# A change to a kernel

A Trainium2 kernel in raw Bass. Each change is traced through the code before it is run; then its result is given, and at the end why.

## The inputs

From the reference program:

~~~python
kernel_name = 'mk_flamingo_gated_d1_seqx_r8_191c3a'
~~~

The reference program's inputs, by name, type and shape:

~~~text
x: float32 [64, 128, 128]
ctx_1024: float32 [64, 77, 128]
g_xattn: float32 [1]
g_ffn: float32 [1]
L0_xattn_wq: float32 [128, 128]
L0_xattn_wk: float32 [128, 128]
L0_xattn_wv: float32 [128, 128]
L0_ffn_Wr: float32 [128, 8]
L0_ffn_br: float32 [8]
L0_ffn_W1: float32 [8, 128, 256]
L0_ffn_b1: float32 [8, 256]
L0_ffn_W2: float32 [8, 256, 128]
L0_ffn_b2: float32 [8, 128]
~~~

## The kernel

This version passes the check below. Parts that the changes do not touch are left out, as marked.

~~~python
from contextlib import ExitStack
import concourse.bass as bass
from concourse import mybir
ALU = mybir.AluOpType
ACT = mybir.ActivationFunctionType
AXIS_X = mybir.AxisListType.X
F32 = mybir.dt.float32
BF16 = mybir.dt.bfloat16
U32 = mybir.dt.uint32
I32 = mybir.dt.int32
EPS = 1e-5
CHUNKS = (8, 12, 12, 12, 12)
DENSE = 8
MAX_LAG = 8
SCORE_LAG = 13
OUT_LAG = 14
ROUTER_LAG = 20
def upper(ap):
    return ap.bitcast(BF16).rearrange("p (n t) -> p n t", t=2)[:, :, 1]
def clip(n, top):
    return max(0, min(n, top))
def flamingo_kernel(nc, x, ctx_t, g_xattn, g_ffn, w_att_t, w_router, b_router, w1, b1, w2, b2, out):
    B, S, D = x.shape
    NG, _, KEYS4 = ctx_t.shape
    NB = B // NG
    KEYS = KEYS4 // NB
    HEADS, DEPTH = 16, D // 16
    PER = 4
    HG = HEADS // PER
    ROWS = 128 // PER
    E = w_router.shape[1]
    HID = w1.shape[1] // E
    HC = HID // 128
    VW = DEPTH + 1
    WIDE = NB * S
    SCALE = 1.0 / float(DEPTH) ** 0.5
    assert S == 128 and D == 128 and NB == 4 and E == 8
    NC = len(CHUNKS)
    SEQ0 = [sum(CHUNKS[:c]) for c in range(NC)]
    QUADS = [(2 * n + 8) // 4 for n in CHUNKS]
    TILES = [4 * q for q in QUADS]
    QUAD0 = [sum(QUADS[:c]) for c in range(NC)]
    NQ = sum(QUADS)
    NMAX, TMAX = max(CHUNKS), max(TILES)
    SB, G0 = sum(CHUNKS), sum(CHUNKS) // NB
    assert SB + DENSE == B and all(n % NB == 0 for n in CHUNKS) and DENSE == 2 * NB
    CHUNK_OF = [c for c, n in enumerate(CHUNKS + (DENSE,)) for _ in range(n)]
    SEQ0.append(SB)
    CHUNK_OF_QUAD = [c for c in range(NC) for _ in range(QUADS[c])]
    LAST_ATT = B + OUT_LAG
    ROUTED = [SEQ0[c] + CHUNKS[c] - NB + ROUTER_LAG for c in range(NC)]
    RANKED = [t + 2 for t in ROUTED]
    PLACED = [t + 5 for t in ROUTED]
    SCATTER_AT, QUAD_AT, ADD_AT = [], [], []
    t = 0
    while len(ADD_AT) < SB:
        late = t >= LAST_ATT
        for _ in range(3 if late else 2):
            last = QUAD0[CHUNK_OF[len(ADD_AT)]] + QUADS[CHUNK_OF[len(ADD_AT)]] - 1 if len(ADD_AT) < SB else NQ
            if len(SCATTER_AT) < SB and PLACED[CHUNK_OF[len(SCATTER_AT)]] < t:
                SCATTER_AT.append(t)
            elif len(QUAD_AT) > last and QUAD_AT[last] + 3 <= t:
                ADD_AT.append(t)
        if len(QUAD_AT) < NQ and t not in RANKED:
            c = CHUNK_OF_QUAD[len(QUAD_AT)]
            whole = SEQ0[c] + CHUNKS[c]
            if len(SCATTER_AT) >= whole and SCATTER_AT[whole - 1] + (2 if late else 4) <= t:
                QUAD_AT.append(t)
        t += 1
    GATHERED = [ADD_AT[b // NB * NB + NB - 1] for b in range(SB)]
    SUM_AT = [GATHERED[b] + (2 if GATHERED[b] >= LAST_ATT else 4 + b % NB // 2) for b in range(SB)]
    assert SUM_AT == sorted(SUM_AT)
    GATED_ALL = B - NB + ROUTER_LAG
    DENSE_AT = []
    t = GATED_ALL + 1
    while len(DENSE_AT) < DENSE // NB * E:
        DENSE_AT.append(t)
        t += 2 if t < QUAD_AT[-1] else 1
    STORE_AT = [SUM_AT[NB * g + NB - 1] + 2 for g in range(G0)] + [DENSE_AT[E - 1] + 2, DENSE_AT[2 * E - 1] + 2]
    SLOTS = max(STORE_AT) + 1
    with ExitStack() as stack:
        def sb(name, shape, dt=F32):
            return stack.enter_context(nc.sbuf_tensor(name, shape, dt))
        def sem(name):
            return stack.enter_context(nc.semaphore(name))
# ... lines 86 to 90 left out
        w1_lo = sb("w1_lo", [128, E * HID], BF16)
        w2_sb = sb("w2_sb", [128, E * HC * D])
        wr_sb = sb("wr_sb", [128, E])
        br_sb = sb("br_sb", [128, E])
        b1_cols = sb("b1_cols", [128, E * HC])
        b2_split = sb("b2_split", [96, E * HID], BF16)
        ones_b = sb("ones_b", [96, 128], BF16)
# ... lines 98 to 106 left out
        upto_one = sb("upto_one", [128, E, E])
        tile_rows = sb("tile_rows", [128, NMAX])
        tile_no = sb("tile_no", [128, TMAX])
        xs_all = sb("xs_all", [128, B, D])
# ... lines 111 to 127 left out
        o_rden = sb("o_rden", [128, HEADS])
        o_norm = sb("o_norm", [128, HEADS, DEPTH])
        stats2 = sb("stats2", [128, 6])
        mv2 = [sb(f"mv2_{i}", [128, NB, 2]) for i in range(2)]
        ve2 = [sb(f"ve2_{i}", [128, NB]) for i in range(2)]
        rstd2 = [sb(f"rstd2_{i}", [128, NB]) for i in range(2)]
        xn2 = sb("xn2", [128, NB, D])
        xT2 = sb("xT2", [128, WIDE])
        rows = [sb(f"rows{i}", [128, NMAX, 2 * D], BF16) for i in range(2)]
        logits = sb("logits", [128, NMAX, E])
        best = [sb(f"best{k}", [128, NMAX]) for k in range(2)]
        is_best = [sb(f"is_best{k}", [128, NMAX, E]) for k in range(2)]
        ranked = [sb(f"ranked{k}", [128, NMAX, E]) for k in range(2)]
        rank_no = [sb(f"rank_no{k}", [128, NMAX]) for k in range(2)]
        chosen = [sb(f"chosen{k}", [128, NMAX, E]) for k in range(2)]
        masked = sb("masked", [128, NMAX, E])
        both = sb("both", [128, NMAX + 1, E], BF16)
        gap = sb("gap", [128, NMAX])
        gap_exp = sb("gap_exp", [128, NMAX])
        gap_one = sb("gap_one", [128, NMAX])
        gap_inv = sb("gap_inv", [128, NMAX])
        gate = [[sb(f"gate{k}_{i}", [128, NMAX]) for i in range(4)] for k in range(2)]
        gate_all = sb("gate_all", [128, DENSE, E])
        more_rows = sb("more_rows", [128, E, NMAX])
        n_tiles = sb("n_tiles", [128, E])
        tile_end_parts = sb("tile_end_parts", [128, E, E])
        tile_end = sb("tile_end", [128, E])
        row0 = sb("row0", [128, E])
        place = sb("place", [128, NMAX, E])
        placed = [sb(f"placed{k}", [128, NMAX, E]) for k in range(2)]
        at_f = [sb(f"at_f{k}", [128, NMAX]) for k in range(2)]
        at = [[sb(f"at{k}_{i}", [128, NMAX], U32) for i in range(4)] for k in range(2)]
        past = sb("past", [128, TMAX, E])
        past_sum = sb("past_sum", [128, TMAX])
        tile_w = [sb(f"tile_w{i}", [128, TMAX], I32) for i in range(2)]
        tile_b = [sb(f"tile_b{i}", [128, TMAX], I32) for i in range(2)]
        xsT = [sb(f"xsT{i}", [128, 2, 512], BF16) for i in range(3)]
        hidden = sb("hidden", [128, 4, 2, HC, 128])
        ys = [sb(f"ys{i}", [128, 4, D]) for i in range(2)]
        back = [sb(f"back{k}", [128, 16, D]) for k in range(2)]
        dense_rows = q_hl
        dense_hidden = [q_st[i][:].rearrange("p h n -> p (h n)").bitcast(F32).rearrange("p (m n) -> p m n", m=HC)
                        for i in range(2)]
        q_dram = [nc.dram_tensor(f"q_dram{i}", [128, 4, WIDE], BF16).ap() for i in range(2)]
        k_dram = [nc.dram_tensor(f"k_dram{i}", [ROWS, 4, HG, KEYS4], BF16).ap() for i in range(2)]
        nm_dram = [nc.dram_tensor(f"nm_dram{i}", [128 // 2, S], BF16).ap() for i in range(2)]
        xs_dram = [nc.dram_tensor(f"xs_dram{i}", [TMAX * 128, 2 * D], BF16).ap() for i in range(2)]
        ys_dram = [nc.dram_tensor(f"ys_dram{i}", [TMAX * 128, D], F32).ap() for i in range(2)]
        flat = "p a b -> p (a b)"
        b2_rows, b2_rest = (back[k][:].rearrange(flat)[0:96, 0:E * D] for k in range(2))
        def bank(name):
            return stack.enter_context(nc.psum_tensor(name, [128, 512], F32))
# ... lines 180 to 187 left out
        def per(name, n):
            return [sem(f"{name}{i}") for i in range(n)]
        s_wa, s_gin, s_w = sem("attention_weights_loaded"), sem("gates_loaded"), sem("expert_weights_loaded")
        s_bias = sem("biases_loaded")
# ... lines 192 to 195 left out
        s_gall = sem("gates_of_all_experts_step")
        p_dhid, p_dy = sem("pe_dense_hidden"), sem("pe_dense_y")
        s_x = per("x_loaded", NG)
        s_ctx = per("ctx_loaded", 2)
# ... lines 200 to 202 left out
        s_clear = per("rows_of_tiles_cleared", 2)
        s_scat = per("rows_scattered", NC)
        s_xs = per("tiles_loaded", 3)
        s_yst = per("outputs_stored", 2)
# ... lines 207 to 218 left out
        s_rt, s_gexp, s_place = sem("routing_step"), sem("gap_exp_made"), sem("places_of_experts_made")
        s_relu, s_ys, s_half, s_sum = sem("hidden_made"), sem("ys_made"), sem("first_output_added"), sem("second_output_added")
        p_k, p_xT1, p_q, p_v, p_nm = (sem("pe_" + n) for n in ("k", "xT1", "q", "v", "max_turned"))
        p_max, p_st, p_pv, p_oT = (sem("pe_" + n) for n in ("max_scores", "scores", "values", "o_turned"))
        p_xT2, p_rt, p_rank, p_hid, p_y = (sem("pe_" + n) for n in ("xT2", "router", "ranks", "hidden", "y"))
        CHOSEN, BOTH, GATED, ROUTE = 12, 14, 18, 33
        FILLS = 12
        SIZES = CHUNKS + (DENSE,)
        def active(s):
            return 0 <= s < B
        def group_on(g):
            return 0 <= g < NG
        def place_of(b):
            c = CHUNK_OF[b]
            return c, b - SEQ0[c]
        def quads_at(s):
            return [q for q in range(NQ) if QUAD_AT[q] == s]
        def quads_before(s):
            return len([q for q in range(NQ) if QUAD_AT[q] < s])
        def ranks_before(s):
            return len([c for c in range(NC) if RANKED[c] < s])
        def max_to(b, h):
            return (max_bank, score_bank[0], score_bank[1], y_bank)[h] if b < NB else max_bank
        def dense_before(s):
            return len([n for n in range(len(DENSE_AT)) if DENSE_AT[n] < s])
        def two_banks(q):
            return QUAD_AT[q] >= GATED_ALL
        def dense_at(s):
            return [n for n in range(len(DENSE_AT)) if DENSE_AT[n] == s]
        def slots(slot):
            for t in range(SLOTS):
                slot(t)
        block = stack.enter_context(nc.Block())
        @block.sync
        def _(sp):
            x_g = x.rearrange("(g i) s d -> g s i d", i=NB)
            out_g = out.rearrange("(g i) s d -> g s i d", i=NB)
            def load_x(g):
                sp.dma_start(xs_all[:, NB * g:NB * (g + 1), :], x_g[g]).then_inc(s_x[g], 16)
            def load_ctx(g):
                if g >= 2:
                    sp.wait_ge(p_v, g - 1)
                sp.dma_start(ctx_in[g % 2][:], ctx_t[g]).then_inc(s_ctx[g % 2], 16)
            def store_k(g):
                sp.wait_ge(s_klo, g + 1)
                if g >= 2:
                    sp.wait_ge(s_kst[(g - 2) % 3], 16 * PER * ((g - 2) // 3 + 1))
                for t, half in ((0, 0), (2, 0), (1, 1)):
                    sp.dma_start(k_dram[g % 2][:, t, :, :].rearrange("p h n -> h p n"), k_hl[g % 2][:, half, :]
                                 ).then_inc(s_kw[g % 2], 16)
# ... lines 269 to 282 left out
            def store_q(g):
                sp.wait_ge(s_qlo, g + 1)
                if g >= 2:
                    sp.wait_ge(s_qst[(g - 2) % 3], 16 * ((g - 2) // 3 + 1))
                sp.dma_start(q_dram[g % 2][:, 0:2, :], q_hl[g % 2][:, 0:1, :].to_broadcast(
                    [128, 2, WIDE])).then_inc(s_qw[g % 2], 16)
                sp.dma_start(q_dram[g % 2][:, 2, :], q_hl[g % 2][:, 1, :]).then_inc(s_qw[g % 2], 16)
            def stack_q(g):
                sp.wait_ge(s_qw[g % 2], 32 * (g // 2 + 1))
                if g >= 3:
                    sp.wait_ge(p_st, HG * NB * (g - 2))
                sp.dma_start(q_st[g % 3][:], q_dram[g % 2].rearrange("(h p) t n -> (p t) h n", h=HG)
                             ).then_inc(s_qst[g % 3], 16)
            def store_max(g, half):
                sp.wait_ge(s_nmT, 2 * g + half + 1)
                sp.dma_start(nm_dram[half], nmT[:]).then_inc(s_nw[half], 16)
            def stack_max(g, half):
                sp.wait_ge(s_nw[half], 16 * (g + 1))
                sp.dma_start(q_st[g % 3][3::16, :, half * 2 * S:(half + 1) * 2 * S],
                             nm_dram[half].rearrange("(a h i) q -> a h (i q)", a=2 * PER, h=HG)).then_inc(s_nst[half][g % 3], 16)
            def load_tiles(q):
                c = CHUNK_OF_QUAD[q]
                sp.wait_ge(s_scat[c], 32 * CHUNKS[c])
                if q >= 3:
                    sp.wait_ge(p_hid, 2 * (q - 2))
                first = 512 * (q - QUAD0[c])
                for h in range(2):
                    sp.dma_start(xsT[q % 3][:, h, :], xs_dram[c % 2][first:first + 512, h * D:(h + 1) * D],
                                 transpose=True).then_inc(s_xs[q % 3], 16)
            def store_out(g):
                if g < G0:
                    sp.wait_ge(s_sum, NB * (g + 1))
                else:
                    sp.wait_ge(s_dsum, NB * E * (g - G0 + 1))
                sp.dma_start(out_g[g], xs_all[:, NB * g:NB * (g + 1), :]).then_inc(s_out, 16)
# ... lines 318 to 352 left out
        def _(pe):
            mm = nc.tensor.matmul
            def seq_cut(b, width):
                return slice((b % NB) * width, (b % NB + 1) * width)
            def project_k(g):
                pe.wait_ge(s_ctx[g % 2], 16 * (g // 2 + 1))
                if g >= 4:
                    pe.wait_ge(s_xT2, clip(g - 3, NG))
                elif g >= 1:
                    pe.wait_ge(s_v, g)
                mm(group_bank[:, 0:KEYS4], wk_sb, ctx_in[g % 2][:], start=True, stop=True).then_inc(p_k, 1)
            def turn_x1(g):
                pe.wait_ge(s_klo, g + 1)
                pe.wait_ge(s_xn1, NB * (g + 1))
                for i in range(NB):
                    last = nc.tensor.transpose(group_bank[:, i * S:(i + 1) * S], xn1[:, i, :], ident[:])
                last.then_inc(p_xT1, 1)
            def project_q(g):
                pe.wait_ge(s_xT1, g + 1)
                mm(group_bank[:], wq_sb, xT1[:], start=True, stop=True).then_inc(p_q, 1)
            def project_v(g):
                pe.wait_ge(s_qlo, g + 1)
                for i in range(NB):
                    last = mm(group_bank[0:KEYS, i * D:(i + 1) * D], ctx_in[g % 2][:, i * KEYS:(i + 1) * KEYS], wv_sb,
                              start=True, stop=True, skip_group_check=True)
                last.then_inc(p_v, 1)
            def turn_x2(g):
                pe.wait_ge(s_v, clip(g + 4, NG))
                if g + 4 > NG:
                    pe.wait_ge(s_xT2, g)
                pe.wait_ge(s_xn2, NB * (g + 1))
                for i in range(NB):
                    last = nc.tensor.transpose(group_bank[:, i * S:(i + 1) * S], xn2[:, i, :], ident[:])
                last.then_inc(p_xT2, 1)
# ... lines 387 to 399 left out
            def turn_max(g, half):
                pe.wait_ge(s_nm, 2 * (2 * g + half + 1))
                b = NB * (g + 2) + 2 * half + 1 - OUT_LAG
                if active(b):
                    pe.wait_ge(s_onorm, b + 1)
                nc.tensor.transpose(o_bank[:].bitcast(BF16)[0:64, 0:S], nm_hl[:].rearrange("p j t c -> p (j t c)"),
                                    ident_b[:]).then_inc(p_nm, 1)
            def scores(b, h):
                g = b // NB
                if b % NB == 0 and h == 0:
                    pe.wait_ge(s_nst[0][g % 3], 16 * (g // 3 + 1))
                if b % NB == 2 and h == 0:
                    pe.wait_ge(s_nst[1][g % 3], 16 * (g // 3 + 1))
                if HG * b + h >= 2:
                    pe.wait_ge(s_exp, HG * b + h - 1)
                for j in range(PER):
                    last = mm(score_bank[h % 2][0:KEYS, j * S:(j + 1) * S], k_st[g % 3][:, h, b % NB, j, :],
                              q_st[g % 3][:, h, seq_cut(b, S)], start=True, stop=True, skip_group_check=True)
                last.then_inc(p_st, 1)
# ... lines 419 to 431 left out
            def turn_o(b, t):
                pe.wait_ge(s_oT, b + 1)
                if t % NB == 0 and group_on(t // NB - 3):
                    pe.wait_ge(s_nmT, 2 * (t // NB - 2))
                if t % NB == 2 and group_on(t // NB - 2):
                    pe.wait_ge(s_nmT, 2 * (t // NB - 2) + 1)
                if b:
                    pe.wait_ge(s_onorm, b)
                for h in range(HG):
                    last = nc.tensor.transpose(o_bank[:, h * S:(h + 1) * S], oT[:, h * S:(h + 1) * S], ident[:])
                last.then_inc(p_oT, 1)
            def route(g, t):
                if g == 0:
                    pe.wait_ge(s_bias, 16 * 3)
                pe.wait_ge(s_max, clip(HG * (t - MAX_LAG) + 2, HG * B))
                if g:
                    pe.wait_ge(s_logit, g)
                pe.wait_ge(s_xT2, g + 1)
                for i in range(NB):
                    last = mm(max_bank[:, router_out][:, i * E:(i + 1) * E], xT2[:, i * S:(i + 1) * S], wr_sb[:],
                              start=True, stop=True, skip_group_check=True)
                last.then_inc(p_rt, 1)
            def ranks(c):
                n = CHUNKS[c]
                pe.wait_ge(s_rt, ROUTE * c + BOTH)
                if quads_before(RANKED[c]):
                    pe.wait_ge(s_ys, quads_before(RANKED[c]))
                o = y_bank[:, 0:(n + 1) * E]
                mm(o, before_b[:], both[:, 0:n + 1, :].rearrange("p n e -> p (n e)"), start=True, stop=False,
                   skip_group_check=True)
                for k in range(n):
                    last = mm(o[:, (k + 1) * E:], ones_sq[:], both[:, k:k + 1, :].to_broadcast([128, n - k, E]),
                              start=False, stop=(k == n - 1), skip_group_check=True)
                last.then_inc(p_rank, 1)
            held = {}
            def name_weights(q):
                c = CHUNK_OF_QUAD[q]
                at_tile = 4 * (q - QUAD0[c])
                if at_tile == 0:
                    pe.wait_ge(s_rt, ROUTE * (c + 1))
                _, held[q] = nc.values_load_multi_w_load_instructions(
                    tile_w[c % 2][0:1, at_tile:at_tile + 4], engines=[mybir.EngineType.PE], min_val=0,
                    max_val=(E - 1) * HID, skip_runtime_bounds_check_because="DVE clamps the expert's number to 0..7")
            def hidden_part(q, half):
# ... lines 476 to 490 left out
                for t in range(2 * half, 2 * half + 2):
                    w = held[q][t]
                    cut = slice(t * 128, (t + 1) * 128)
                    for m in range(HC):
# ... lines 495 to 498 left out
                        last = mm(o, w_hi[:, at_w], tiles[:, 1, cut], start=False, stop=True, skip_group_check=True)
                last.then_inc(p_hid, 1)
            def rows_out(q):
                pe.wait_ge(s_relu, 2 * q + 2)
# ... lines 503 to 515 left out
            def dense_units(n):
# ... lines 517 to 521 left out
                if n:
                    pe.wait_ge(s_drelu, HC * n)
                w_hi = upper(w1_sb[:])
                for m in range(HC):
# ... lines 526 to 530 left out
                    mm(score_bank[m][:], w_hi[:, cut], dense_rows[g % 2][:, 1, :], start=False, stop=True,
                       skip_group_check=True).then_inc(p_dhid, 1)
            def dense_out(n):
                e = n % E
                to = (oT_bank, o_bank)[n % 2]
                pe.wait_ge(s_drelu, HC * (n + 1))
                if n == 0:
                    pe.wait_ge(s_oT, B)
# ... lines 539 to 543 left out
                for i in range(NB):
                    o = to[:, i * D:(i + 1) * D]
                    mm(o, ones_b[:], b2_split[:, e * HID:e * HID + D], start=True, stop=False, skip_group_check=True)
                    for m in range(HC):
                        last = mm(o, dense_hidden[n % 2][:, m, i * S:(i + 1) * S],
                                  w2_sb[:, (e * HC + m) * D:(e * HC + m + 1) * D], start=False, stop=(m == HC - 1),
                                  skip_group_check=True)
                last.then_inc(p_dy, 1)
            def slot(t):
                u, r = t // NB, t % NB
# ... lines 554 to 613 left out
        def _(act):
            copy = nc.scalar.copy
            def clear_k(i):
                copy(k_st[i][:].rearrange("p h i j k -> p (h i) (j k)"), zeros_b[:, None, 0:KEYS4].to_broadcast(
                    [128, HG * NB, KEYS4])).then_inc(s_kzero, 1)
            def turned_max(g, half):
                k = 2 * g + half
                act.wait_ge(p_nm, k + 1)
                if k:
                    act.wait_ge(s_nw[(k - 1) % 2], 16 * ((k - 1) // 2 + 1))
                copy(nmT[:], o_bank[:].bitcast(BF16)[0:64, 0:S]).then_inc(s_nmT, 1)
            def output_rows(b):
                act.wait_ge(p_pv, HG * (b + 1))
                if b:
                    act.wait_ge(p_oT, b)
                copy(oT[:], oT_bank[:]).then_inc(s_oT, 1)
            def exp_scores(b, h):
                act.wait_ge(p_st, HG * b + h + 1)
                if b:
                    act.wait_ge(p_pv, HG * (b - 1) + h + 1)
                nc.scalar.activation(probs[h][:], score_bank[h % 2][0:KEYS, :], ACT.Exp, scale=SCALE).then_inc(s_exp, 1)
            def k_high(g):
                act.wait_ge(p_k, g + 1)
                if g >= 2:
                    act.wait_ge(s_kw[g % 2], 48 * (g // 2))
                copy(k_hl[g % 2][:, 0, :], group_bank[:, 0:KEYS4]).then_inc(s_khi, 1)
            def q_high(g):
                act.wait_ge(p_q, g + 1)
                if g >= 2:
                    act.wait_ge(s_qw[g % 2], 32 * (g // 2))
                copy(q_hl[g % 2][:, 0, :], group_bank[:]).then_inc(s_qhi, 1)
            def turned_x1(g):
                act.wait_ge(p_xT1, g + 1)
                if g:
                    act.wait_ge(p_q, g)
                copy(xT1[:], group_bank[:]).then_inc(s_xT1, 1)
            def v_columns(g):
                act.wait_ge(p_v, g + 1)
                if g == 0:
                    act.wait_ge(s_fill, FILLS)
                if g >= 3:
                    act.wait_ge(p_pv, HG * NB * (g - 2))
                copy(v_cols[g % 3][:, :, :, 0:DEPTH], group_bank[0:KEYS, :].rearrange(
                    "p (i h d) -> p i h d", i=NB, h=HEADS)).then_inc(s_v, 1)
            def turned_x2(g):
                act.wait_ge(p_xT2, g + 1)
                if g:
                    act.wait_ge(p_rt, g)
                copy(xT2[:], group_bank[:]).then_inc(s_xT2, 1)
            def rows_high(g):
                c, i = place_of(NB * g)
                act.wait_ge(s_xn2, NB * (g + 1))
                if i == 0 and c < 2:
                    act.wait_ge(s_b2s, 5)
                if i == 0 and c >= 2:
                    act.wait_ge(s_scat[c - 2], 32 * CHUNKS[c - 2])
                copy(rows[c % 2][:, i:i + NB, 0:D], xn2[:]).then_inc(s_rhi, 1)
            held = {}
            def name_biases(q):
                c = CHUNK_OF_QUAD[q]
                at_tile = 4 * (q - QUAD0[c])
                if at_tile == 0:
                    act.wait_ge(s_rt, ROUTE * (c + 1))
                if q == 0:
                    act.wait_ge(s_b1c, 16)
                _, held[q] = nc.values_load_multi_w_load_instructions(
                    tile_b[c % 2][0:1, at_tile:at_tile + 4], engines=[mybir.EngineType.Activation], min_val=0,
                    max_val=(E - 1) * HC, skip_runtime_bounds_check_because="DVE clamps the expert's number to 0..7")
            def relu(q, half):
                k = 2 * q + half
                act.wait_ge(p_hid, k + 1)
                if q >= 2:
                    act.wait_ge(p_y, q - 1)
# ... lines 687 to 694 left out
            def outputs(q):
                act.wait_ge(p_y, q + 1)
                if q >= 2:
                    act.wait_ge(s_yst[q % 2], 16 * (q // 2))
                copy(ys[q % 2][:].rearrange("p t d -> p (t d)"), y_bank[:]).then_inc(s_ys, 1)
            def store_y(q):
                c = CHUNK_OF_QUAD[q]
                act.wait_ge(s_ys, q + 1)
                if q == QUAD0[c] and c >= 2:
                    for g in range(SEQ0[c - 2] // NB, SEQ0[c - 1] // NB):
                        act.wait_ge(s_back[g], 16 * 2 * NB)
                first = 512 * (q - QUAD0[c])
                act.dma_start(ys_dram[c % 2][first:first + 512, :].rearrange(
                    "(t p) w -> p t w", p=128), ys[q % 2][:]).then_inc(s_yst[q % 2], 16)
            def gap_exponent(c):
                n = SIZES[c]
                act.wait_ge(s_rt, ROUTE * c + CHOSEN)
                nc.scalar.activation(gap_exp[:, 0:n], gap[:, 0:n], ACT.Exp).then_inc(s_gexp, 1)
            def b2_part(k):
                halves = b2_split[:].rearrange("p (e t d) -> p e t d", e=E, t=2)[:, :, 0, :]
                r = slice(32 * k, 32 * k + 1)
                part = (upper(b2_rows[r, :]), upper(b2_rest[r, :]), b2_rows[r, :])[k]
                act.wait_ge(s_fill, FILLS)
                act.wait_ge(s_b2s, 2)
                copy(halves[r], part.rearrange("p (e d) -> p e d", e=E)).then_inc(s_b2s, 1)
            def dense_rows_high(g):
                act.wait_ge(s_xT2, g + 1)
                act.wait_ge(s_qw[g % 2], 32 * (NG // 2))
                copy(dense_rows[g % 2][:, 0, :], xT2[:]).then_inc(s_dhi, 1)
            def dense_relu(n):
                for m in range(HC):
                    j = (n % E) * HC + m
                    act.wait_ge(p_dhid, HC * n + m + 1)
                    if n >= 2:
                        act.wait_ge(p_dy, n - 1)
                    if n == 0 and m == 0:
                        act.wait_ge(s_b1c, 16)
                    nc.scalar.activation(dense_hidden[n % 2][:, m, :], score_bank[m][:], ACT.Relu,
                                         bias=b1_cols[:, j:j + 1]).then_inc(s_drelu, 1)
# ... lines 734 to 819 left out
        def _(dve):
            V = nc.vector
            def stats1_of(b):
                dve.wait_ge(s_x[b // NB], 16)
                if b:
                    dve.wait_ge(s_mv1, b)
                V.bn_stats(stats1[:], xs_all[:, b, :]).then_inc(s_bn1, 1)
            def mean_var1(b):
                g, i = b // NB, b % NB
                dve.wait_ge(s_bn1, b + 1)
                if i == 0 and g >= 2:
                    dve.wait_ge(s_xn1, NB * (g - 1))
                V.bn_aggr(mv1[g % 2][:, i, :], stats1[:]).then_inc(s_mv1, 1)
            def var_eps1(g):
                dve.wait_ge(s_mv1, NB * (g + 1))
                if g >= 2:
                    dve.wait_ge(s_rstd1, g - 1)
                V.tensor_scalar_add(ve1[g % 2][:], mv1[g % 2][:, :, 1], EPS).then_inc(s_ve1, 1)
            def normed1(g):
                dve.wait_ge(s_rstd1, g + 1)
                if g:
                    dve.wait_ge(p_xT1, g)
                for i in range(NB):
                    V.tensor_scalar(xn1[:, i, :], xs_all[:, NB * g + i, :], mv1[g % 2][:, i, 0:1],
                                    rstd1[g % 2][:, i:i + 1], ALU.subtract, ALU.mult).then_inc(s_xn1, 1)
            def stats2_of(b):
                dve.wait_ge(s_x1, b + 1)
                if b:
                    dve.wait_ge(s_mv2, b)
                V.bn_stats(stats2[:], xs_all[:, b, :]).then_inc(s_bn2, 1)
            def mean_var2(b):
                g, i = b // NB, b % NB
                dve.wait_ge(s_bn2, b + 1)
                if i == 0 and g >= 2:
                    dve.wait_ge(s_xn2, NB * (g - 1))
                V.bn_aggr(mv2[g % 2][:, i, :], stats2[:]).then_inc(s_mv2, 1)
            def var_eps2(g):
                dve.wait_ge(s_mv2, NB * (g + 1))
                if g >= 2:
                    dve.wait_ge(s_rstd2, g - 1)
                V.tensor_scalar_add(ve2[g % 2][:], mv2[g % 2][:, :, 1], EPS).then_inc(s_ve2, 1)
            def normed2(g):
                dve.wait_ge(s_rstd2, g + 1)
                if g:
                    dve.wait_ge(p_xT2, g)
                    dve.wait_ge(s_rlo, clip(g, G0))
                for i in range(NB):
                    V.tensor_scalar(xn2[:, i, :], xs_all[:, NB * g + i, :], mv2[g % 2][:, i, 0:1],
                                    rstd2[g % 2][:, i:i + 1], ALU.subtract, ALU.mult).then_inc(s_xn2, 1)
            def rows_low(g):
                c, i = place_of(NB * g)
                dve.wait_ge(s_rhi, g + 1)
                V.tensor_tensor(rows[c % 2][:, i:i + NB, D:2 * D], xn2[:], rows[c % 2][:, i:i + NB, 0:D],
                                ALU.subtract).then_inc(s_rlo, 1)
            def k_low(g):
                dve.wait_ge(s_khi, g + 1)
                V.tensor_tensor(k_hl[g % 2][:, 1, :], group_bank[:, 0:KEYS4], k_hl[g % 2][:, 0, :],
                                ALU.subtract).then_inc(s_klo, 1)
            def q_low(g):
                dve.wait_ge(s_qhi, g + 1)
                V.tensor_tensor(q_hl[g % 2][:, 1, :], group_bank[:], q_hl[g % 2][:, 0, :],
                                ALU.subtract).then_inc(s_qlo, 1)
            def head_max(b, h):
                g, i = b // NB, b % NB
                dve.wait_ge(p_max, HG * b + h + 1)
                if i % 2 == 0 and h == 0 and g:
                    dve.wait_ge(s_nm, 2 * (2 * g - 1 + i // 2))
                V.tensor_reduce(neg_max[:, i // 2, :, h, i % 2], max_to(b, h)[:, 0:PER * KEYS].rearrange(
                    "p (j k) -> p j k", j=PER), AXIS_X, ALU.max, negate=True).then_inc(s_max, 1)
            def max_halves(g, half):
                maxes = neg_max[:, half].rearrange("p j h i -> p (j h i)")
                hi = upper(maxes).rearrange("p (j c) -> p j c", j=PER)
                dve.wait_ge(s_max, HG * (NB * g + 2 * half + 2))
                if 2 * g + half:
                    dve.wait_ge(p_nm, 2 * g + half)
                V.tensor_copy(nm_hl[:, :, 0, :], hi).then_inc(s_nm, 1)
                V.tensor_tensor(nm_hl[:, :, 1, :], maxes.rearrange("p (j c) -> p j c", j=PER), hi,
                                ALU.subtract).then_inc(s_nm, 1)
            def heads_normed(b):
                heads = o_bank[:].rearrange("p (h v) -> p h v", h=HEADS)
                dve.wait_ge(p_oT, b + 1)
                if b:
                    dve.wait_ge(s_onorm, b)
                V.reciprocal(o_rden[:], heads[:, :, DEPTH]).then_inc(s_rden, 1)
                dve.wait_ge(s_rden, b + 1)
                if b:
                    dve.wait_ge(s_x1, b)
                V.tensor_tensor(o_norm[:], heads[:, :, 0:DEPTH], o_rden[:].unsqueeze(2).to_broadcast(
                    [128, HEADS, DEPTH]), ALU.mult).then_inc(s_onorm, 1)
            def add_attention(b):
                if b == 0:
                    dve.wait_ge(s_tanh, 1)
                dve.wait_ge(s_xn1, NB * (b // NB + 1))
                dve.wait_ge(s_onorm, b + 1)
                V.scalar_tensor_tensor(out=xs_all[:, b, :], in0=o_norm[:].rearrange("p h d -> p (h d)"),
                                       scalar=tanh_g[:, 0:1], in1=xs_all[:, b, :], op0=ALU.mult,
                                       op1=ALU.add).then_inc(s_x1, 1)
            def make_logits(g):
                c, i = place_of(NB * g)
                dve.wait_ge(p_rt, g + 1)
                if i == 0 and c:
                    dve.wait_ge(s_rt, ROUTE * (c - 1) + 6)
                V.tensor_tensor(logits[:, i:i + NB, :], max_bank[:, router_out].rearrange("p (i e) -> p i e", i=NB),
                                br_sb[:, None, :].to_broadcast([128, NB, E]), ALU.add).then_inc(s_logit, 1)
            def choose(c, k):
                n, r = SIZES[c], ROUTE * c + 6 * k
                cube = [128, n, E]
                values = (logits if k == 0 else masked)[:, 0:n, :]
                if k == 0:
                    dve.wait_ge(s_logit, (SEQ0[c] + n) // NB)
                    dve.wait_ge(s_fill, FILLS)
                if r:
                    dve.wait_ge(s_rt, r)
                V.tensor_reduce(best[k][:, 0:n], values, AXIS_X, ALU.max).then_inc(s_rt, 1)
                dve.wait_ge(s_rt, r + 1)
                V.tensor_tensor(is_best[k][:, 0:n, :], values, best[k][:, 0:n].unsqueeze(2).to_broadcast(cube),
                                ALU.is_equal).then_inc(s_rt, 1)
                dve.wait_ge(s_rt, r + 2)
                V.tensor_tensor(ranked[k][:, 0:n, :], is_best[k][:, 0:n, :],
                                countdown[:, None, :].to_broadcast(cube), ALU.mult).then_inc(s_rt, 1)
                dve.wait_ge(s_rt, r + 3)
                V.tensor_reduce(rank_no[k][:, 0:n], ranked[k][:, 0:n, :], AXIS_X, ALU.max).then_inc(s_rt, 1)
                dve.wait_ge(s_rt, r + 4)
                V.tensor_tensor(chosen[k][:, 0:n, :], ranked[k][:, 0:n, :],
                                rank_no[k][:, 0:n].unsqueeze(2).to_broadcast(cube), ALU.is_equal).then_inc(s_rt, 1)
                dve.wait_ge(s_rt, r + 5)
                if k == 0:
                    V.scalar_tensor_tensor(out=masked[:, 0:n, :], in0=chosen[0][:, 0:n, :], scalar=-3.0e38,
                                           in1=values, op0=ALU.mult, op1=ALU.add).then_inc(s_rt, 1)
                else:
                    V.tensor_tensor(gap[:, 0:n], best[1][:, 0:n], best[0][:, 0:n], ALU.subtract).then_inc(s_rt, 1)
            def choose_both(c):
                n, r = CHUNKS[c], ROUTE * c + CHOSEN
                if c:
                    dve.wait_ge(p_rank, c)
                V.memset(both[:, n, :], 0.0).then_inc(s_rt, 1)
                dve.wait_ge(s_rt, r + 1)
                V.tensor_tensor(both[:, 0:n, :], chosen[0][:, 0:n, :], chosen[1][:, 0:n, :], ALU.add).then_inc(s_rt, 1)
            def make_gates(c):
                n, r = SIZES[c], ROUTE * c + (BOTH if c < NC else CHOSEN)
                first, second = gate[0][c % 4][:, 0:n], gate[1][c % 4][:, 0:n]
                dve.wait_ge(s_gexp, c + 1)
                V.tensor_scalar_add(gap_one[:, 0:n], gap_exp[:, 0:n], 1.0).then_inc(s_rt, 1)
                dve.wait_ge(s_rt, r + 1)
                V.reciprocal(gap_inv[:, 0:n], gap_one[:, 0:n]).then_inc(s_rt, 1)
                dve.wait_ge(s_rt, r + 2)
                if c >= 4:
                    dve.wait_ge(s_sum, SEQ0[c - 3])
                V.tensor_scalar(first, gap_inv[:, 0:n], tanh_g[:, 1:2], None, ALU.mult).then_inc(s_rt, 1)
                dve.wait_ge(s_rt, r + 3)
                V.tensor_tensor(second, first, gap_exp[:, 0:n], ALU.mult).then_inc(s_rt, 1)
            def gates_of_all():
                first, second = (gate[k][NC % 4][:, 0:DENSE].unsqueeze(2).to_broadcast([128, DENSE, E]) for k in range(2))
                dve.wait_ge(s_rt, ROUTE * NC + CHOSEN + 4)
                V.tensor_tensor(placed[0][:, 0:DENSE, :], chosen[0][:, 0:DENSE, :], first, ALU.mult).then_inc(s_gall, 1)
                V.tensor_tensor(placed[1][:, 0:DENSE, :], chosen[1][:, 0:DENSE, :], second, ALU.mult).then_inc(s_gall, 1)
                dve.wait_ge(s_gall, 2)
                V.tensor_tensor(gate_all[:], placed[0][:, 0:DENSE, :], placed[1][:, 0:DENSE, :], ALU.add).then_inc(s_gall, 1)
            def dense_rows_low(g):
                dve.wait_ge(s_dhi, g - G0 + 1)
                V.tensor_tensor(dense_rows[g % 2][:, 1, :], xT2[:], dense_rows[g % 2][:, 0, :],
                                ALU.subtract).then_inc(s_dlo, 1)
            def dense_add(n):
                g, e = G0 + n // E, n % E
                y = (oT_bank, o_bank)[n % 2]
                dve.wait_ge(p_dy, n + 1)
                if n == 0:
                    dve.wait_ge(s_gall, 3)
                if e == 0:
                    dve.wait_ge(s_xn2, NB * (g + 1))
                else:
                    dve.wait_ge(s_dsum, NB * n)
                for i in range(NB):
                    to = xs_all[:, NB * g + i, :]
                    V.scalar_tensor_tensor(out=to, in0=y[:, i * D:(i + 1) * D],
                                           scalar=gate_all[:, NB * g + i - SB, e:e + 1], in1=to, op0=ALU.mult,
                                           op1=ALU.add).then_inc(s_dsum, 1)
            def count_tiles(c):
                n, r = CHUNKS[c], ROUTE * c + GATED
                ranks = y_bank[:, 0:(n + 1) * E].rearrange("p (n e) -> p n e", e=E)
                dve.wait_ge(p_rank, c + 1)
                dve.wait_ge(s_rt, r)
                V.tensor_tensor(more_rows[:, :, 0:n], ranks[:, n, :].unsqueeze(2).to_broadcast([128, E, n]),
                                tile_rows[:, None, 0:n].to_broadcast([128, E, n]), ALU.is_gt).then_inc(s_rt, 1)
                dve.wait_ge(s_rt, r + 1)
                V.tensor_reduce(n_tiles[:], more_rows[:, :, 0:n], AXIS_X, ALU.add).then_inc(s_rt, 1)
                dve.wait_ge(s_rt, r + 2)
                V.tensor_tensor(tile_end_parts[:], upto[:], n_tiles[:, None, :].to_broadcast([128, E, E]),
                                ALU.mult).then_inc(s_rt, 1)
                dve.wait_ge(s_rt, r + 3)
# ... lines 1010 to 1012 left out
                dve.wait_ge(s_rt, r + 5)
                V.scalar_tensor_tensor(out=place[:, 0:n, :], in0=row0[:, None, :].to_broadcast([128, n, E]),
                                       scalar=128.0, in1=ranks[:, 0:n, :], op0=ALU.mult,
                                       op1=ALU.add).then_inc(s_place, 1)
            def find_places(c, k):
                n, r = CHUNKS[c], ROUTE * c + GATED + 5 + 3 * k
                if k == 0:
                    dve.wait_ge(s_place, c + 1)
                V.tensor_tensor(placed[k][:, 0:n, :], chosen[k][:, 0:n, :], place[:, 0:n, :], ALU.mult).then_inc(s_rt, 1)
                dve.wait_ge(s_rt, r + 1)
                V.tensor_reduce(at_f[k][:, 0:n], placed[k][:, 0:n, :], AXIS_X, ALU.add).then_inc(s_rt, 1)
                dve.wait_ge(s_rt, r + 2)
                if c >= 4:
                    for g in range(SEQ0[c - 4] // NB, SEQ0[c - 3] // NB):
                        dve.wait_ge(s_back[g], 16 * 2 * NB)
                V.tensor_copy(at[k][c % 4][:, 0:n], at_f[k][:, 0:n]).then_inc(s_rt, 1)
            def name_experts(c):
                T, r = TILES[c], ROUTE * c + GATED + 11
                V.tensor_tensor(past[:, 0:T, :], tile_no[:, 0:T].unsqueeze(2).to_broadcast([128, T, E]),
                                tile_end[:, None, :].to_broadcast([128, T, E]), ALU.is_ge).then_inc(s_rt, 1)
                dve.wait_ge(s_rt, r + 1)
                V.tensor_reduce(past_sum[:, 0:T], past[:, 0:T, :], AXIS_X, ALU.add).then_inc(s_rt, 1)
                dve.wait_ge(s_rt, r + 2)
                if c >= 2:
                    dve.wait_ge(p_hid, 2 * QUAD0[c - 1])
                if c >= 2:
                    dve.wait_ge(s_relu, 2 * QUAD0[c - 1])
                V.tensor_scalar(tile_b[c % 2][:, 0:T], past_sum[:, 0:T], E - 1.0, float(HC), ALU.min,
                                ALU.mult).then_inc(s_rt, 1)
                V.tensor_scalar(tile_w[c % 2][:, 0:T], past_sum[:, 0:T], E - 1.0, float(HID), ALU.min,
                                ALU.mult).then_inc(s_rt, 1)
            def add_experts(b):
                g = b // NB
                c, i = place_of(b)
                to = xs_all[:, b, :]
                dve.wait_ge(s_back[g], 16 * 2 * NB)
                dve.wait_ge(s_rt, ROUTE * c + GATED)
                V.scalar_tensor_tensor(out=to, in0=back[0][:, b % 16, :], scalar=gate[0][c % 4][:, i:i + 1], in1=to,
                                       op0=ALU.mult, op1=ALU.add).then_inc(s_half, 1)
                dve.wait_ge(s_half, b + 1)
                V.scalar_tensor_tensor(out=to, in0=back[1][:, b % 16, :], scalar=gate[1][c % 4][:, i:i + 1], in1=to,
                                       op0=ALU.mult, op1=ALU.add).then_inc(s_sum, 1)
            def split_experts(part):
                half = slice(part * (E * HID // 2), (part + 1) * (E * HID // 2))
                dve.wait_ge(s_w, 16 * 8)
                V.tensor_tensor(w1_lo[:, half], w1_sb[:, half], upper(w1_sb[:])[:, half],
                                ALU.subtract).then_inc(s_wlo, 1)
            def routing_step(c, step):
                if step == 0:
                    choose(c, 0)
                if step == 1:
                    choose(c, 1)
                    choose_both(c)
                if step == 2:
                    make_gates(c)
                if step == 3:
                    count_tiles(c)
                if step == 4:
                    find_places(c, 0)
                    find_places(c, 1)
                if step == 5:
                    name_experts(c)
            def slot(t):
# ... lines 1076 to 1106 left out
                for b in range(SB):
                    if SUM_AT[b] == t:
                        add_experts(b)
                for n in dense_at(t - 1):
                    dense_add(n)
                if active(mx):
# ... lines 1113 to 1121 left out
                if t in (33, 34):
                    split_experts(t - 33)
                for c in range(NC):
                    if ROUTED[c] <= t <= PLACED[c]:
                        routing_step(c, t - ROUTED[c])
                if t == GATED_ALL:
                    choose(NC, 0)
                    choose(NC, 1)
                    make_gates(NC)
                    gates_of_all()
            V.memset(zeros_b[:], 0.0).then_inc(s_zeros, 1)
            V.memset(oT_bank[:], 0.0).then_inc(s_ozero, 1)
            slots(slot)
        @block.gpsimd
        def _(pool):
            G = nc.gpsimd
            def rstd1_of(g):
                pool.wait_ge(s_ve1, g + 1)
                if g >= 2:
                    pool.wait_ge(s_xn1, NB * (g - 1))
                G.tensor_tensor(rstd1[g % 2][:], ve1[g % 2][:], power[:], ALU.pow).then_inc(s_rstd1, 1)
            def rstd2_of(g):
                pool.wait_ge(s_ve2, g + 1)
                if g >= 2:
                    pool.wait_ge(s_xn2, NB * (g - 1))
                G.tensor_tensor(rstd2[g % 2][:], ve2[g % 2][:], power[:], ALU.pow).then_inc(s_rstd2, 1)
            def keep_pace(t, n, k):
                if t < LAST_ATT:
                    pool.wait_ge(p_st, clip(HG * (t - SCORE_LAG) + 2 * n + k, HG * B))
                elif k == 0:
                    if n == 0:
                        pool.wait_ge(p_hid, 2 * quads_before(t))
                    if n == 1:
                        pool.wait_ge(p_hid, 2 * quads_before(t) + len(quads_at(t)))
                    if n >= 2:
                        pool.wait_ge(p_y, quads_before(t))
                    if dense_before(t):
                        pool.wait_ge(p_dhid, HC * dense_before(t))
            def scatter(b, n):
                c, i = place_of(b)
                if i == 0:
                    if c < 2:
                        pool.wait_ge(s_clear[c], 16 * 8)
                    pool.wait_ge(s_rt, ROUTE * (c + 1))
                    pool.wait_ge(s_rlo, (SEQ0[c] + CHUNKS[c]) // NB)
                    if c >= 2:
                        for q in range(QUAD0[c - 1] - 3, QUAD0[c - 1]):
                            pool.wait_ge(s_xs[q % 3], 32 * (q // 3 + 1))
                for k in range(2):
                    keep_pace(SCATTER_AT[b], n, k)
                    G.indirect_dma_start(out=xs_dram[c % 2], out_offset=bass.IndirectOffsetOnAxis(
                        ap=at[k][c % 4][:, i:i + 1], axis=0), in_=rows[c % 2][:, i, :],
                        in_offset=None).then_inc(s_scat[c], 16)
            def gather(b, n):
                g = b // NB
                c, i = place_of(b)
                if i == 0:
                    last = QUAD0[c] + QUADS[c] - 1
                    for q in (last - 1, last):
                        pool.wait_ge(s_yst[q % 2], 16 * (q // 2 + 1))
                if b % NB == 0 and g >= 4:
                    pool.wait_ge(s_sum, NB * (g - 3))
                for k in range(2):
                    keep_pace(ADD_AT[b], n, k)
                    G.indirect_dma_start(out=back[k][:, b % 16, :], out_offset=None,
                                         in_=ys_dram[c % 2][0:TILES[c] * 128, :],
                                         in_offset=bass.IndirectOffsetOnAxis(ap=at[k][c % 4][:, i:i + 1], axis=0)
                                         ).then_inc(s_back[g], 16)
            def split_bias(of, rest, done):
                pool.wait_ge(s_bias, 16 * 3)
                G.tensor_tensor(rest, of, upper(of), ALU.subtract).then_inc(done, 1)
                pool.wait_ge(done, 1)
                G.tensor_tensor(of[64:96], rest[64:96], upper(rest[64:96]), ALU.subtract).then_inc(done, 1)
                pool.wait_ge(done, 2)
            def slot(t):
                u, r = t // NB, t % NB
# ... lines 1198 to 1215 left out
            G.memset(ident_b[:], 0.0).then_inc(s_ident0, 1)
            pool.wait_ge(s_ident0, 2)
            for t in (ident, ident_b):
                G.affine_select(out=t[:], in_=t[:], compare_op=ALU.not_equal, fill=1.0, base=0,
# ... lines 1220 to 1225 left out
            for t in v_cols:
                G.memset(t[:, :, :, DEPTH], 1.0).then_inc(s_fill, 1)
            pool.wait_ge(s_power, 1)
            pool.wait_ge(s_fill, 4)
            G.affine_select(out=before_b[:], in_=ones_sq[:], compare_op=ALU.is_gt, fill=0.0, base=0,
                            pattern=[[1, 128]], channel_multiplier=-1).then_inc(s_fill, 1)
# ... lines 1232 to 1240 left out
def kernel(x, ctx_1024, g_xattn, g_ffn, L0_xattn_wq, L0_xattn_wk, L0_xattn_wv, L0_ffn_Wr, L0_ffn_br,
# ... lines 1242 to 1247 left out
    B, K, D = ctx.shape
    E, _, H = np.asarray(L0_ffn_W1).shape
# ... lines 1250 to 1263 left out
    aps = [nc.dram_tensor(k, v.shape, mybir.dt.from_np(v.dtype), kind="ExternalInput").ap()
           for k, v in arrays.items()]
    out = nc.dram_tensor("out", x.shape, F32, kind="ExternalOutput").ap()
# ... lines 1267 to 1270 left out
~~~

## The check

Each version is built for the chip and then run in the instruction-level simulator with its race detector on. The run must end, and the outputs must be finite and agree with the reference within bounds. A version can fail by a data race, a semaphore race, a deadlock, NaN or inf, wrong values, a read of memory that it has not written, or a refusal by the build. The simulator fills memory that was never written with NaN and refuses most reads of bytes that still belong to an earlier tile. The race detector takes semaphore waits and drains, with what follows from them, as order. Queue order serves between TensorE's matmuls and transposes, except in the row-tile case below; on another engine it does not order a compute instruction's write after an earlier compute instruction's read, whatever the distance. It also counts as data races, when nothing orders them, two engines on one PSUM bank and 32-partition quadrant, reads included; two matmuls from different row tiles of one tiling mode into one bank and quadrant; and two Pool instructions in which different Q7 cores both read or both write the same 16 partitions, the cores being counted from each operand's start partition. A wait on an engine's compute instruction covers its earlier compute instructions. Most reads of SBUF or PSUM bytes last written under another tensor's name are refused, padding included.

## Change 1, to the kernel above

~~~diff
--- before.py
+++ after.py
@@ -9,7 +9,7 @@
 U32 = mybir.dt.uint32
 I32 = mybir.dt.int32
 EPS = 1e-5
-CHUNKS = (8, 12, 12, 12, 12)
+CHUNKS = (12, 12, 12, 12, 8)
 DENSE = 8
 MAX_LAG = 8
 SCORE_LAG = 13
@@ -55,7 +55,7 @@
     t = 0
     while len(ADD_AT) < SB:
         late = t >= LAST_ATT
-        for _ in range(3 if late else 2):
+        for _ in range(2):
             last = QUAD0[CHUNK_OF[len(ADD_AT)]] + QUADS[CHUNK_OF[len(ADD_AT)]] - 1 if len(ADD_AT) < SB else NQ
             if len(SCATTER_AT) < SB and PLACED[CHUNK_OF[len(SCATTER_AT)]] < t:
                 SCATTER_AT.append(t)
@@ -146,7 +146,7 @@
         gap_exp = sb("gap_exp", [128, NMAX])
         gap_one = sb("gap_one", [128, NMAX])
         gap_inv = sb("gap_inv", [128, NMAX])
-        gate = [[sb(f"gate{k}_{i}", [128, NMAX]) for i in range(4)] for k in range(2)]
+        gate = [[sb(f"gate{k}_{i}", [128, NMAX]) for i in range(5)] for k in range(2)]
         gate_all = sb("gate_all", [128, DENSE, E])
         more_rows = sb("more_rows", [128, E, NMAX])
         n_tiles = sb("n_tiles", [128, E])
@@ -957,19 +957,19 @@
                 V.tensor_tensor(both[:, 0:n, :], chosen[0][:, 0:n, :], chosen[1][:, 0:n, :], ALU.add).then_inc(s_rt, 1)
             def make_gates(c):
                 n, r = SIZES[c], ROUTE * c + (BOTH if c < NC else CHOSEN)
-                first, second = gate[0][c % 4][:, 0:n], gate[1][c % 4][:, 0:n]
+                first, second = gate[0][c % 5][:, 0:n], gate[1][c % 5][:, 0:n]
                 dve.wait_ge(s_gexp, c + 1)
                 V.tensor_scalar_add(gap_one[:, 0:n], gap_exp[:, 0:n], 1.0).then_inc(s_rt, 1)
                 dve.wait_ge(s_rt, r + 1)
                 V.reciprocal(gap_inv[:, 0:n], gap_one[:, 0:n]).then_inc(s_rt, 1)
                 dve.wait_ge(s_rt, r + 2)
-                if c >= 4:
-                    dve.wait_ge(s_sum, SEQ0[c - 3])
+                if c >= 5:
+                    dve.wait_ge(s_sum, SEQ0[c - 4])
                 V.tensor_scalar(first, gap_inv[:, 0:n], tanh_g[:, 1:2], None, ALU.mult).then_inc(s_rt, 1)
                 dve.wait_ge(s_rt, r + 3)
                 V.tensor_tensor(second, first, gap_exp[:, 0:n], ALU.mult).then_inc(s_rt, 1)
             def gates_of_all():
-                first, second = (gate[k][NC % 4][:, 0:DENSE].unsqueeze(2).to_broadcast([128, DENSE, E]) for k in range(2))
+                first, second = (gate[k][NC % 5][:, 0:DENSE].unsqueeze(2).to_broadcast([128, DENSE, E]) for k in range(2))
                 dve.wait_ge(s_rt, ROUTE * NC + CHOSEN + 4)
                 V.tensor_tensor(placed[0][:, 0:DENSE, :], chosen[0][:, 0:DENSE, :], first, ALU.mult).then_inc(s_gall, 1)
                 V.tensor_tensor(placed[1][:, 0:DENSE, :], chosen[1][:, 0:DENSE, :], second, ALU.mult).then_inc(s_gall, 1)
@@ -1047,10 +1047,10 @@
                 to = xs_all[:, b, :]
                 dve.wait_ge(s_back[g], 16 * 2 * NB)
                 dve.wait_ge(s_rt, ROUTE * c + GATED)
-                V.scalar_tensor_tensor(out=to, in0=back[0][:, b % 16, :], scalar=gate[0][c % 4][:, i:i + 1], in1=to,
+                V.scalar_tensor_tensor(out=to, in0=back[0][:, b % 16, :], scalar=gate[0][c % 5][:, i:i + 1], in1=to,
                                        op0=ALU.mult, op1=ALU.add).then_inc(s_half, 1)
                 dve.wait_ge(s_half, b + 1)
-                V.scalar_tensor_tensor(out=to, in0=back[1][:, b % 16, :], scalar=gate[1][c % 4][:, i:i + 1], in1=to,
+                V.scalar_tensor_tensor(out=to, in0=back[1][:, b % 16, :], scalar=gate[1][c % 5][:, i:i + 1], in1=to,
                                        op0=ALU.mult, op1=ALU.add).then_inc(s_sum, 1)
             def split_experts(part):
                 half = slice(part * (E * HID // 2), (part + 1) * (E * HID // 2))
@@ -1148,15 +1148,21 @@
             def keep_pace(t, n, k):
                 if t < LAST_ATT:
                     pool.wait_ge(p_st, clip(HG * (t - SCORE_LAG) + 2 * n + k, HG * B))
-                elif k == 0:
+                    return
+                if quads_at(t):
                     if n == 0:
-                        pool.wait_ge(p_hid, 2 * quads_before(t))
-                    if n == 1:
-                        pool.wait_ge(p_hid, 2 * quads_before(t) + len(quads_at(t)))
-                    if n >= 2:
+                        pool.wait_ge(p_hid, 2 * quads_before(t) + k)
+                    elif k == 0:
                         pool.wait_ge(p_y, quads_before(t))
-                    if dense_before(t):
-                        pool.wait_ge(p_dhid, HC * dense_before(t))
+                    else:
+                        pool.wait_ge(p_hid, 2 * quads_before(t) + 2)
+                if dense_at(t):
+                    if n == 0:
+                        pool.wait_ge(p_dhid, HC * dense_before(t) + k)
+                    elif k == 0:
+                        pool.wait_ge(p_dhid, HC * dense_before(t) + HC)
+                    elif dense_at(t - 1):
+                        pool.wait_ge(p_dy, dense_before(t))
             def scatter(b, n):
                 c, i = place_of(b)
                 if i == 0:
~~~

### Trace

1. Hunks in order.
- `CHUNKS` becomes (12, 12, 12, 12, 8): every derived table (`SEQ0`, `QUADS`, `TILES`, the slots) changes.
- The schedule loop gives two Pool operations per slot, also when late.
- `gate` gets five buffers per k instead of four.
- `make_gates`: index `c % 5`; the wait becomes `if c >= 5: s_sum >= SEQ0[c - 4]`.
- `gates_of_all` reads `NC % 5`.
- `add_experts` reads `c % 5`.
- `keep_pace`: new late waits on `p_hid`, `p_y`, `p_dhid`, `p_dy`.

2. Tables. B = 64, SB = 56, G0 = 14. `SEQ0` = 0, 12, 24, 36, 48, 56. `QUADS` = 8, 8, 8, 8, 6; `QUAD0` = 0, 8, 16, 24, 32; NQ = 38. `TILES` = 32, 32, 32, 32, 24. `NMAX` = 12 and `TMAX` = 32 are unchanged, as is SB. The asserts hold. A chunk of 12 has 24 full tiles' worth of rows plus at most 7 partial ones, 31 <= 32; a chunk of 8 has 16 + 7 = 23 <= 24. The only SBUF growth is two tiles of 48 bytes per partition.

3. Routing slots. `ROUTED` = 28, 40, 52, 64, 72; `RANKED` = 30, 42, 54, 66, 74; `PLACED` = 33, 45, 57, 69, 77. `GATED_ALL` = 80 and `LAST_ATT` = 78.

4. The schedule loop by hand.
- Scatters: chunk 0 in 34-39, chunk 1 in 46-51, chunk 2 in 58-63, chunk 3 in 70-75, chunk 4 in 78-81.
- Quads: q0-7 in 43-50; q8-15 in 55-62; q16-22 in 67-73 and q23 in 75 (74 is in `RANKED`); q24-31 in 78-85; q32-37 in 86-91.
- Gathers: 0-9 in 53-57, 10-11 in 64, 12-21 in 65-69, 22-23 in 76, 24-35 in 82-87, 36-47 in 88-93, 48-55 in 94-97.
- Last sums per group: 59, 61, 69, 71, 73, 81, 85, 87, 89, 91, 93, 95, 97, 99. `SUM_AT` is sorted.
- `DENSE_AT` = 81, 83, 85, 87, 89, 91, then 92-101. The last store is at 103.

5. Does chunk 4's gate write lose a needed wait? It now writes buffer 4, which nobody used before, so no earlier reader exists. The dense pass is c = 5, buffer 0, last read by chunk 0's `add_experts`. It waits for `s_sum` >= `SEQ0[1]` = 12, and the twelfth sum reads `gate[1][0]` after `s_half` reached 12. Both reads are covered. Sum 11 is issued in slot 69 and `make_gates(5)` in slot 80 on the same queue, so the wait can be met.

6. Do all readers follow the new index? Dense reads 5 % 5 = 0, and `add_experts` reads `c % 5`; chunk 4 reads buffer 4 after `s_rt >= ROUTE * c + GATED`. All printed uses agree.

7. `at` keeps four buffers. `find_places(4)` in slot 76 waits for `s_back[0..2]`, whose gathers are issued by slot 64. The range now covers three groups because `SEQ0[1]` = 12. No cycle, and chunk 0's indices are no longer needed.

8. `back[k][:, b % 16, :]`: the gather of g waits for `s_sum >= NB * (g - 3)`. For g = 6 (slot 82) it needs 12, summed by 69; g = 9 (88) needs 24, by 81; g = 12 (94) needs 36, by 89; g = 13 (96) needs 40, by 91. All earlier slots.

9. `rows` reuse: `rows_high` for g = 6, 9, 12 waits for whole chunks 0, 1, 2, scattered by 39, 51, 63. The groups reach routing at 4g + 20 = 44, 56, 68, and normalization comes a little earlier. The exact slot is left out. The scatters' waits in `keep_pace` are `p_st` counts of slots up to 39, 51, 63, which do not need those later rows.

10. `xs_dram` reuse: scatter of chunk 4 in slot 78 waits for the loads of q21, 22, 23; q23 is in slot 75. Can another load meet that count? `load_tiles(q)` waits for `p_hid >= 2 * (q - 2)`, so the load three quads on is issued only after hidden work of the earlier one. No mixed increments. Chunk 0 now spans 32 tiles, and `xs_dram` is sized by `TMAX`. The clear lines are left out; chunk 2 already used 32 tiles of that buffer before the change.

11. `name_experts(4)`, slot 77, needs `p_hid` and `s_relu` >= 2 * `QUAD0[3]` = 48, thus q23, slot 75. This is tighter than before. q23's routing values came from chunk 2, its tiles from slots 58-63, so it needs nothing of DVE slot 77. The relu slot itself is left out.

12. `y_bank`: `ranks(4)` in slot 74 waits for `s_ys >= quads_before(74)` = 23, that is q22 in slot 73. A quad in the slot right before a rank slot also occurred with the old table: q0 at 37 beside `RANKED` 38, and the next at 39. The same engine order is therefore exercised, though `rows_out`'s own waits are left out.

13. `ys_dram` reuse, the tightest place. `store_y(32)` waits for `s_back[6..8]`, gathered up to slot 87, while q32 is in slot 86. Could ACT and Pool wait on each other? The last gather at 87 (n = 1, k = 1) waits for `p_hid >= 2 * 33 + 2` = 68, the second half of q33, and before that for `p_y >= 33` and `p_dhid >= 8`. `store_y(32)` stands after `s_ys >= 33`, so both relus of q32 and `outputs(32)` are already done. `two_banks(33)` is true, which suggests q33's halves need only q32's relus, but the waits in `hidden_part` are left out. For q24 the gathers end at 76, before slot 78. The printed lines show no cycle.

14. Late `keep_pace`. At t = 78, `quads_before` = 24: waits are `p_hid` 48, 49, then `p_y` 24, then `p_hid` 50. PE's slot 78 work is q24, whose tiles were scattered by 75. At t = 86, q32 needs scatters that ended at 81. No slot waits for its own scatters.

15. Dense waits: at t = 81 `p_dhid` >= 0, 1, then HC. At t = 92 the last wait is `p_dy >= dense_before(92)` = 6, `dense_out(5)`, whose units are slot 91; DVE adds it under `dense_at(t - 1)`, slot 92. At t = 97 it is 11. Earlier dense additions stand behind sums whose gathers were issued at least two slots before, so no loop closes. Could the Pool engine's last `rstd2_of` be held behind such a wait in 78 or 79? Before 78 the same function already waits for three of the four score counts of the same slot, so following PE within a slot is not new; the exact order in `slot` is left out.

16. Gathers read `ys_dram` only after `s_yst` of the last two quads; older ones are covered because `outputs(q)` waits for the store two quads back. For chunk 4 these are q36, q37: 16 * 19 on each semaphore, and both have 19 stores. Exact.

17. `both` for n = 8 after n = 12: the memset of column 8 waits for `p_rank >= 4`, which follows chunk 3's write and read. The smaller range is safe.

18. Weighing. The riskiest new write is the dense gates in buffer 0, closed by `dve.wait_ge(s_sum, SEQ0[c - 4])`. The largest remaining risk is a deadlock around `store_y(32)` or slots 77-79, in lines partly left out; nothing printed closes such a cycle. The forecast is that the version passes.

Verdict before the run: it passes the check (chance of passing: 80 in 100).

### Result

The version passed the check. It also gave the right result on a Trainium2 chip.

## Why change 1 passed

A near version deadlocked:

~~~text
DeadlockException: Deadlock detected!
simulate(): machine quiescent with 10 timeline(s) still parked — deadlock:
  Core 0: DVE waits for an instruction of its own.
  Core 0: DVE is stuck at I-19005 (TensorScalarPtr, kernel.py:968): second_output_added (Sem224) is 22 and must be >= 24. DVE I-19017 (TensorScalarPtr, kernel.py:1053) would add 1, but comes 7 instructions after this wait, on the same engine; 33 more instructions would add to it.
[cut]
~~~

From that version to this one:

~~~diff
--- before.py
+++ after.py
@@ -147,5 +147,5 @@
         gap_one = sb("gap_one", [128, NMAX])
         gap_inv = sb("gap_inv", [128, NMAX])
-        gate = [[sb(f"gate{k}_{i}", [128, NMAX]) for i in range(4)] for k in range(2)]
+        gate = [[sb(f"gate{k}_{i}", [128, NMAX]) for i in range(5)] for k in range(2)]
         gate_all = sb("gate_all", [128, DENSE, E])
         more_rows = sb("more_rows", [128, E, NMAX])
@@ -958,5 +958,5 @@
             def make_gates(c):
                 n, r = SIZES[c], ROUTE * c + (BOTH if c < NC else CHOSEN)
-                first, second = gate[0][c % 4][:, 0:n], gate[1][c % 4][:, 0:n]
+                first, second = gate[0][c % 5][:, 0:n], gate[1][c % 5][:, 0:n]
                 dve.wait_ge(s_gexp, c + 1)
                 V.tensor_scalar_add(gap_one[:, 0:n], gap_exp[:, 0:n], 1.0).then_inc(s_rt, 1)
@@ -964,11 +964,11 @@
                 V.reciprocal(gap_inv[:, 0:n], gap_one[:, 0:n]).then_inc(s_rt, 1)
                 dve.wait_ge(s_rt, r + 2)
-                if c >= 4:
-                    dve.wait_ge(s_sum, SEQ0[c - 3])
+                if c >= 5:
+                    dve.wait_ge(s_sum, SEQ0[c - 4])
                 V.tensor_scalar(first, gap_inv[:, 0:n], tanh_g[:, 1:2], None, ALU.mult).then_inc(s_rt, 1)
                 dve.wait_ge(s_rt, r + 3)
                 V.tensor_tensor(second, first, gap_exp[:, 0:n], ALU.mult).then_inc(s_rt, 1)
             def gates_of_all():
-                first, second = (gate[k][NC % 4][:, 0:DENSE].unsqueeze(2).to_broadcast([128, DENSE, E]) for k in range(2))
+                first, second = (gate[k][NC % 5][:, 0:DENSE].unsqueeze(2).to_broadcast([128, DENSE, E]) for k in range(2))
                 dve.wait_ge(s_rt, ROUTE * NC + CHOSEN + 4)
                 V.tensor_tensor(placed[0][:, 0:DENSE, :], chosen[0][:, 0:DENSE, :], first, ALU.mult).then_inc(s_gall, 1)
@@ -1048,8 +1048,8 @@
                 dve.wait_ge(s_back[g], 16 * 2 * NB)
                 dve.wait_ge(s_rt, ROUTE * c + GATED)
-                V.scalar_tensor_tensor(out=to, in0=back[0][:, b % 16, :], scalar=gate[0][c % 4][:, i:i + 1], in1=to,
+                V.scalar_tensor_tensor(out=to, in0=back[0][:, b % 16, :], scalar=gate[0][c % 5][:, i:i + 1], in1=to,
                                        op0=ALU.mult, op1=ALU.add).then_inc(s_half, 1)
                 dve.wait_ge(s_half, b + 1)
-                V.scalar_tensor_tensor(out=to, in0=back[1][:, b % 16, :], scalar=gate[1][c % 4][:, i:i + 1], in1=to,
+                V.scalar_tensor_tensor(out=to, in0=back[1][:, b % 16, :], scalar=gate[1][c % 5][:, i:i + 1], in1=to,
                                        op0=ALU.mult, op1=ALU.add).then_inc(s_sum, 1)
             def split_experts(part):
~~~

The place most likely to break is the dense `make_gates(5)`, run by DVE in slot 80. The near version keeps four gate buffers. There c = 5 takes buffer 1, chunk 1's, and waits for `s_sum >= SEQ0[2]` = 24. With the new table the gathers of sequences 22 and 23 are issued in slot 76. `SUM_AT` then puts sums 20 and 21 in slot 80 and 22 and 23 in slot 81. `add_experts` comes before the gates within a slot, so the count is 22 when DVE stops. The missing sums stand behind the wait on the same queue. This agrees with the message: 22, must be 24, next increment 7 instructions later. The message's one plus 33 more make the 34 sums left of 56.

With five buffers c = 5 takes buffer 0 and runs `dve.wait_ge(s_sum, SEQ0[c - 4])`, a count of 12. Sum 11, the twelfth, is issued in slot 69. `c % 5` in `add_experts` matches, and chunk 4 gets the unused buffer 4.

The original kernel waited for `SEQ0[2]` = 20. By its schedule sum 19 falls in slot 77, before 80.

The rule comes from the code and the message: an engine cannot pass a wait whose increments come later in its own program.

The trace in hindsight. Step 5 decided it: the dense gates wait for 12 sums, and the twelfth is issued in slot 69, ahead of `make_gates(5)` in slot 80. The schedule in step 4 holds, including sums 22 and 23 in slot 81, for which the near version waits in slot 80; the trace never said that the old ring would deadlock. The pass settles the open doubts about a cycle around `store_y(32)` (step 13), the relu slot (step 11), `rows_out` (step 12), the clears (step 10) and the order in `slot` (step 15), all of which rested on left-out lines. The chip run gave the right result too.

To carry over. When chunk sizes or the operations per slot change, recompute for each reused buffer the slot of the last release its wait needs; if the waiting engine makes that release itself, it must come earlier in that engine's program.
